# A change to a kernel

A Trainium2 kernel in raw Bass. Each change is traced through the code before it is run; then its result is given, and at the end why.

## The inputs

The reference program's inputs, by name, type and shape:

~~~text
x: float32 [32, 64, 256]
ctx_512: float32 [32, 64, 64]
L0_attn_conv_w: float32 [256, 1, 4]
L0_attn_conv_b: float32 [256]
L0_attn_x_proj_w: float32 [160, 256]
L0_attn_dt_proj_w: float32 [256, 128]
L0_attn_dt_proj_b: float32 [256]
L0_attn_A_log: float32 [256, 16]
L0_attn_D_param: float32 [256]
L0_xattn_Wq: float32 [2048, 256]
L0_xattn_w_kc_q: float32 [16, 128, 192]
L0_xattn_w_kc_kv: float32 [16, 128, 64]
L0_xattn_W_qr: float32 [16, 192, 64]
L0_xattn_W_kr: float32 [16, 64, 64]
L0_xattn_Wo: float32 [256, 2048]
L0_ffn_gate_w: float32 [8, 256]
L0_ffn_w1: float32 [8, 256, 176]
L0_ffn_w2: float32 [8, 176, 256]
L0_ffn_w3: float32 [8, 256, 176]
L0_ffn_sw1: float32 [256, 176]
L0_ffn_sw2: float32 [176, 256]
L0_ffn_sw3: float32 [256, 176]
~~~

## The kernel

This version passes the check below. Parts that the changes do not touch are left out, as marked.

~~~python
import numpy as np
import concourse.bass as bass
import concourse.mybir as mybir
from contextlib import ExitStack
P = 128
D = 256
KD = D // P
T_ALL, SEQ = 2048, 64
GT = 512
NG = T_ALL // GT
TT = GT // P
NB = GT // SEQ
NBP = NB // 2
NS, RANK, TAPS = 16, 128, 4
H, DC, DQ, R = 16, 64, 192, 64
HP = H // 2
QT = 2 * DQ // P
E, HID = 8, 176
MT = -(-((E + 1) * HID) // P)
RING = 3
LOG_FLOOR = 1e-38
EPS = 1e-5
UNITS = [0, 0, 0, 0, 0, 2, 2, 2] + [1, 1, 1, 0, 1, 1, 0, 1, 1, 0, 1, 1, 1]
TAIL_AT = (1, 5)
assert len(UNITS) == HP + MT and sum(UNITS) == NS
def states(step, ahead):
    first = sum(UNITS[:step])
    return range(first, first + UNITS[step]) if ahead else range(0)
LN_PARTS = (1, 1, 2)
def ln_var(k):
    return 2 * TT // LN_PARTS[k] + 2
def ln_out(k):
    return 3 * TT // LN_PARTS[k] + 6
CONV_N = KD * TAPS
SP_M, SP_DT, SP_N = 1, 12, 13
SMALL = 1 / 64
SPLIT_N = 4
UNIT_N = 4
TAIL_YT, TAIL_X1, TAIL_N = 2, 4, 4
KV_N = 5
PROD_N = 2 * QT
SM_MAX, SM_N = 1, 2
POOL_ADDS = (5, 10, 14)
DOWN_LAG = 6
GATE_N = 29
FFN_N = 2
def before(g, per, s, depth):
    return g * per + max(0, s + 1 - depth)
CREDIT = {"sync": {"out_done": 16},
          "tensor": dict.fromkeys(["pe_hu", "pe_ctx", "pe_sc", "pe_w2", "pe_qp", "pe_at", "pe_comb",
                                   "pe_qb"], 1),
          "scalar": dict.fromkeys(["act_g", "act_hq", "act_b", "act_c"], 1),
          "gpsimd": dict.fromkeys(["pool_at", "pool_act", "pool_hc", "kv"], 1),
          "vector": dict.fromkeys(["x2_ready", "ffn", "unit", "tail", "y_add"], 1)}
CREDIT_OF = {name: c for names in CREDIT.values() for name, c in names.items()}
class Sems(dict):
    def at(self, name, n):
        return self[name], n + CREDIT_OF.get(name, 0)
class Steps:
    def __init__(self, eng, s, name, per):
        self.eng, self.s, self.name, self.per, self.k, self.base = eng, s, name, per, 0, 0
    def start(self, round_):
        assert self.k in (0, self.per), (self.k, self.per)
        self.base, self.k = round_ * self.per, 0
        return self
    def mark(self, instruction):
        self.k += 1
        instruction.then_inc(self.s[self.name], 1)
    def at(self, k):
        return self.s.at(self.name, self.base + k)
    def link(self, instruction):
        self.mark(instruction)
        self.eng.wait_ge(*self.at(self.k))
def build(nc, a, out):
    f32, bf16 = mybir.dt.float32, mybir.dt.bfloat16
    ALU, ACT, AX = mybir.AluOpType, mybir.ActivationFunctionType, mybir.AxisListType
    ctx = ExitStack()
    with ctx:
        def sb(name, shape, dt=f32):
            return ctx.enter_context(nc.sbuf_tensor(name, shape, dt))
        def sem(name):
            return ctx.enter_context(nc.semaphore(name))
        ident = sb("ident", [P, P])
        sel_bc = sb("sel_bc", [96, 2 * NS, P], bf16)
        sel_comb = sb("sel_comb", [96, MT, P], bf16)
# ... lines 86 to 93 left out
        dtw = sb("dtw", [RANK, D])
        gate_w = sb("gate_w", [P, KD, E])
        prio = sb("prio", [P, E])
        minus_half = sb("minus_half", [P, TT])
        wf = sb("wf", [P, KD, H * DQ])
        n_mat = sb("n_mat", [P, HP, 2, 4, DC])
        u_mat = sb("u_mat", [P, HP, D])
        w2 = sb("w2", [P, MT, D])
        w13 = sb("w13", [P, RING, 2, KD, P])
        x_raw = sb("x_raw", [P, TT, D])
        x1 = sb("x1", [P, TT, D])
        x2 = sb("x2", [P, TT, D])
        ln_stats = [sb(f"ln_stats{k}", [P, TT, 6]) for k in range(3)]
        ln_mv = [sb(f"ln_mv{k}", [P, TT, 2]) for k in range(3)]
        ln_s = [sb(f"ln_s{k}", [P, 3, TT]) for k in range(3)]
        conv_in = sb("conv_in", [P, KD, NB, SEQ + TAPS - 1])
        xc = sb("xc", [P, KD, GT])
# ... lines 111 to 138 left out
        at = [0]
# ... lines 140 to 160 left out
        x3t = part(KD * GT).rearrange("p (k n) -> p k n", k=KD)
        th_f = part(2 * GT).rearrange("p (k n) -> p k n", k=2)
        xn3 = region[:, 0:TT * D].rearrange("p (t d) -> p t d", t=TT)
# ... lines 164 to 168 left out
        comb_t = sb("comb_t", [96, GT], bf16)
        bank = [ctx.enter_context(nc.psum_tensor(f"bank{i}", [P, GT], f32)) for i in range(8)]
        px, y_ps = bank[0], [bank[1], bank[2]]
        q_ps, r2, r3 = [bank[3], bank[4], bank[5]], bank[6], bank[7]
        hu_ps = [bank[3], bank[4], bank[5]]
        x3_ps = [bank[5], bank[6]]
# ... lines 175 to 186 left out
        LN_SEM = [("ln1", "pow1"), ("ln2", "pow2"), ("ln3", "pow3")]
        @block.sync
        def _(sp):
            for name, c in CREDIT["sync"].items():
                sp.sem_inc(s[name], c)
            def load(name, dst, src):
                sp.dma_start(dst, src).then_inc(s[name], 16)
            def load_x(g):
                sp.wait_ge(*s.at("tail", g * TAIL_N))
                load("ld_x", x_raw[:, :, :], a["x"][bass.ds(g * GT, GT), :].rearrange("(n p) d -> p n d", p=P))
            def load_ctx(g):
                sp.wait_ge(*s.at("kv", g * KV_N))
                src = a["ctx"][bass.ds(g * GT, GT), :].rearrange("(b l) d -> l b d", l=SEQ)
                for dup in range(2):
                    load("ld_c", kr[dup * SEQ:(dup + 1) * SEQ, :, :], src)
            def stream_w13(g):
                for m in range(MT):
                    sp.wait_ge(*s.at("pe_hu", before(g, MT, m, RING)))
                    load(f"ld_w13_{m % RING}", w13[:, m % RING], a["w13"][m])
            load_x(0)
# ... lines 207 to 229 left out
            def store(g):
                sp.wait_ge(*s.at("x2_ready", (g + 1) * 4))
                sp.dma_start(out[bass.ds(g * GT, GT), :].rearrange("(n p) d -> p n d", p=P),
                             x2[:, :, :]).then_inc(s["out_done"], 16)
# ... lines 234 to 242 left out
        def _(pool):
# ... lines 244 to 256 left out
            def rstd(k, g):
                dve_sem, pool_sem = LN_SEM[k]
                for part_ in range(LN_PARTS[k]):
                    ts = slice(part_ * TT // LN_PARTS[k], (part_ + 1) * TT // LN_PARTS[k])
                    pool.wait_ge(*s.at(dve_sem, (g * LN_PARTS[k] + part_) * ln_out(k) + ln_var(k)))
                    nc.gpsimd.tensor_tensor(ln_s[k][:, 1, ts], ln_s[k][:, 0, ts], minus_half[:, ts],
                                            ALU.pow).then_inc(s[pool_sem], 1)
# ... lines 264 to 278 left out
            def unit(g, n):
                pool.wait_ge(*s.at("unit", (g * NS + n) * UNIT_N + 4))
                pool.wait_ge(*s.at("act_c", g * NS + n + 1))
                if n:
                    pool.wait_ge(*s.at("y_add", g * (NS - 1) + n - 1))
                else:
                    pool.wait_ge(*s.at("tail", g * TAIL_N))
                c = c_sb[:, n % 2:n % 2 + 1, :].to_broadcast([P, KD, GT])
                nc.gpsimd.tensor_tensor(hc[:, :, :] if n else y[:, :, :], h[:, :, :], c,
                                        ALU.mult).then_inc(s["pool_hc"], 1)
                if n in POOL_ADDS:
                    pool.wait_ge(*s.at("pool_hc", g * NS + n + 1))
                    nc.gpsimd.tensor_tensor(y[:, :, :], y[:, :, :], hc[:, :, :], ALU.add).then_inc(s["y_add"], 1)
            def norm(g, p):
                n = g * HP + p
                pool.wait_ge(*s.at("softmax", n * SM_N + SM_N))
                pool.wait_ge(*s.at("pe_at", n))
                inv = sm_s[:, 2, :].unsqueeze(2).to_broadcast([P, NB, SEQ])
                nc.gpsimd.tensor_tensor(sh, ex, inv, ALU.mult).then_inc(s["pool_at"], 1)
            def ffn_tile(g, m):
                n = g * MT + m
                pool.wait_ge(*s.at("ffn", (n + 1) * FFN_N))
                pool.wait_ge(*s.at("act_g", n + 1))
                nc.gpsimd.tensor_tensor(act_h[:, m, :], th_f[:, m % 2, :], gw[:, m % 2, :],
                                        ALU.mult).then_inc(s["pool_act"], 1)
# ... lines 304 to 328 left out
        def _(act):
            for name, c in CREDIT["scalar"].items():
                act.sem_inc(s[name], c)
            def evict(dst, src, name):
                nc.scalar.activation(dst, src, ACT.Copy).then_inc(s[name], 1)
            act.wait_ge(*s.at("ld_mix", 7 * 16))
            nc.scalar.activation(a_neg[:, :, :], a_neg[:, :, :], ACT.Exp).then_inc(s["a_ready"], 1)
            def front_conv_in(g):
                act.wait_ge(*s.at("pe_x1t", g + 1))
                for k in range(KD):
                    evict(conv_in[:, k, :, TAPS - 1:], y_ps[k][:, :].rearrange("p (b t) -> p b t", b=NB),
                          "act_conv_in")
            def front_tanh(g):
                act.wait_ge(*s.at("conv", (g + 1) * CONV_N))
                nc.scalar.activation(th_c, acc[:, :, :], ACT.Tanh).then_inc(s["act_tanh"], 1)
            def front_proj(g):
                act.wait_ge(*s.at("pe_proj", 2 * g + 1))
                evict(dt_raw, px[:, :], "act_dt_raw")
                act.wait_ge(*s.at("pe_proj", 2 * g + 2))
                evict(bc_hi[:, :], y_ps[0][0:96, :], "act_bc_hi")
                evict(bc_parts[0:32, :], y_ps[0][0:32, :], "act_bc_part")
            def front_z(g):
                act.wait_ge(*s.at("pe_z", g + 1))
                for k in range(KD):
                    nc.scalar.activation(zs[:, k, :], y_ps[k][:, :], ACT.Identity,
                                         bias=dt_b[:, k:k + 1]).then_inc(s["act_z"], 1)
            def front_log(g):
                act.wait_ge(*s.at("softplus", g * SP_N + SP_M))
                nc.scalar.activation(sp_e[:, :, :], sp_e[:, :, :], ACT.Exp).then_inc(s["act_e"], 1)
                act.wait_ge(*s.at("act_e", g + 1))
                nc.scalar.activation(sp_ln[:, :, :], sp_e[:, :, :], ACT.Ln, bias=1.0).then_inc(s["act_ln"], 1)
            def decay(g, n):
                act.wait_ge(*s.at("unit", before(g, NS, n, 2) * UNIT_N))
                act.wait_ge(*s.at("softplus", g * SP_N + SP_DT))
                for k in range(KD):
                    dst = da[:, n % 2, k, :].rearrange("p (b t) -> p b t", b=NB)[:, :, 1:]
                    src = dt_[:, k, :].rearrange("p (b t) -> p b t", b=NB)[:, :, 1:]
                    nc.scalar.activation(dst, src, ACT.Exp, scale=a_neg[:, k, n:n + 1]).then_inc(s["act_da"], 1)
            def take_b(g, n):
                act.wait_ge(*s.at("pe_b", g * NS + n + 1))
                act.wait_ge(*s.at("unit", before(g, NS, n, 2) * UNIT_N))
                evict(b_sb[:, n % 2, :], y_ps[0][:, :], "act_b")
            def take_c(g, n):
                act.wait_ge(*s.at("pe_c", g * NS + n + 1))
                act.wait_ge(*s.at("pool_hc", before(g, NS, n, 2)))
                evict(c_sb[:, n % 2, :], px[:, :], "act_c")
            def fetch(g, n):
                take_b(g, n)
                decay(g, n)
                take_c(g, n)
            def tail_hq(g):
                act.wait_ge(*s.at("pe_x2t", g + 1))
                act.wait_ge(*s.at("pe_qb", g * HP * QT))
                for k in range(KD):
                    evict(hq[:, k, :], tail_ps[k][:, :], "act_hq")
            def keys(g):
                act.wait_ge(*s.at("pe_kv", g + 1))
                act.wait_ge(*s.at("pe_sc", g * HP))
                for k, b in enumerate((q_ps[1], r3)):
                    evict(kb[:, 4 * k:4 * k + 4, :], b[:, :].rearrange("p (b c) -> p b c", c=P), "act_kb")
            def pair_qp(g, p):
                n = g * HP + p
                act.wait_ge(*s.at("pe_qp", n + 1))
                act.wait_ge(*s.at("pe_sc", n))
                evict(qp, r2[:, :], "act_qp")
            def pair_at(g, p):
                n = g * HP + p
                act.wait_ge(*s.at("pe_at", n + 1))
                act.wait_ge(*s.at("pe_ctx", n))
                evict(at_t, r3[:, :].rearrange("p (b s) -> p b s", b=NBP), "act_at")
            def pair_exp(g, p):
                n = g * HP + p
# ... lines 401 to 406 left out
            def pair_ctx(g, p):
                n = g * HP + p
                act.wait_ge(*s.at("pe_ctx", n + 1))
                if p == 0:
                    act.wait_ge(*s.at("pe_w2", g))
                evict(ctx_t[:, p, :], r3[:, :], "act_ctx")
            def ffn_tile(g, m):
                n = g * MT + m
                act.wait_ge(*s.at("pe_hu", n + 1))
                act.wait_ge(*s.at("pool_act", before(g, MT, m, 2)))
                nc.scalar.activation(th_f[:, m % 2, :], hu_ps[2 * m % 3][:, :], ACT.Tanh,
                                     scale=0.5).then_inc(s["act_tf"], 1)
            def ffn_gate(g, m):
                n = g * MT + m
                act.wait_ge(*s.at("pe_g", n + 1))
                act.wait_ge(*s.at("pool_act", before(g, MT, m, 2)))
                evict(gw[:, m % 2, :], r3[:, :], "act_g")
            act.wait_ge(*s.at("a_ready", 1))
            nc.scalar.mul(a_neg[:, :, :], a_neg[:, :, :], -1.0).then_inc(s["a_ready"], 1)
            act.wait_ge(*s.at("a_ready", 2))
            front_conv_in(0)
            front_tanh(0)
            front_proj(0)
            front_z(0)
            front_log(0)
            def fold_query(hd):
                act.wait_ge(*s.at("pe_prep1", hd + 1))
                for k in range(KD):
                    evict(wf[:, k, hd * DQ:(hd + 1) * DQ], bank[3 + hd % 2][:, k * DQ:(k + 1) * DQ], "prep1_out")
            def fold_pair(p):
                act.wait_ge(*s.at("pe_prep2", p + 1))
                for c in range(2):
                    src = bank[3 + 2 * c + p % 2][:, 0:4 * DC].rearrange("p (b d) -> p b d", b=4)
                    evict(n_mat[:, p, c, 0:4:3, :], src[:, 0:4:3, :], "prep2_out")
                    for b, rows in ((1, slice(0, SEQ)), (2, slice(SEQ, P))):
                        evict(n_mat[rows, p, c, b, :], src[rows, b, :], "prep2_out")
                act.wait_ge(*s.at("pe_prep3", p + 1))
                evict(u_mat[:, p, :], bank[7][:, 0:D], "prep3_out")
            act.wait_ge(*s.at("mem_set", 8))
            fetch(0, 0)
            for n in range(NS):
                if n < NS // 4:
                    for hd in range(4 * n, 4 * n + 4):
                        fold_query(hd)
                if n >= NS // 2:
                    fold_pair(n - NS // 2)
                if n + 1 < NS:
                    fetch(0, n + 1)
            tail_hq(0)
            keys(0)
            def body(g, ahead):
                for p in range(HP):
                    now = states(p, ahead)
                    pair_qp(g, p)
                    if ahead and p == 1:
                        front_tanh(g + 1)
                    if ahead and p == 2:
                        front_proj(g + 1)
                    if ahead and p == 3:
                        front_z(g + 1)
                    for n in now[:1]:
                        take_b(g + 1, n)
                    if p:
                        pair_at(g, p - 1)
                    for n in now[:1]:
                        take_c(g + 1, n)
                    pair_exp(g, p)
                    if ahead and p == 0:
                        front_conv_in(g + 1)
                    for n in now[:1]:
                        decay(g + 1, n)
                    for n in now[1:]:
                        take_b(g + 1, n)
                    if p:
                        pair_ctx(g, p - 1)
                    for n in now[1:]:
                        take_c(g + 1, n)
                        decay(g + 1, n)
                    if ahead and p == 3:
                        front_log(g + 1)
                pair_at(g, HP - 1)
                pair_ctx(g, HP - 1)
                act.wait_ge(*s.at("pe_x3t", 2 * g + 2))
                for k in range(KD):
                    evict(x3t[:, k, :], x3_ps[k][:, :], "act_x3t")
                act.wait_ge(*s.at("pe_logit", g + 1))
                nc.scalar.activation(gt[0][:, :, :], r3[:, 0:TT * E].rearrange("p (t e) -> p t e", e=E),
                                     ACT.Exp, scale=-1.0).then_inc(s["act_ge"], 1)
                for m in range(MT):
                    now = states(HP + m, ahead)
                    for n in now:
                        take_b(g + 1, n)
                    ffn_tile(g, m)
                    if m == 1:
                        act.wait_ge(*s.at("pe_comb", g + 1))
                        evict(comb_t[:, :], r3[0:96, :], "act_comb")
                    if m:
                        ffn_gate(g, m - 1)
                    for n in now:
                        take_c(g + 1, n)
                        decay(g + 1, n)
                ffn_gate(g, MT - 1)
                if ahead:
                    tail_hq(g + 1)
                    keys(g + 1)
            with act.Fori(0, NG - 1) as i:
                body(i, True)
            body(NG - 1, False)
        @block.vector
        def _(dve):
            for name, c in CREDIT["vector"].items():
                dve.sem_inc(s[name], c)
            V = nc.vector
            dve.wait_ge(*s.at("ld_mix", 7 * 16))
            V.tensor_scalar(conv_w[:, :, :], conv_w[:, :, :], 0.5, None, ALU.mult).then_inc(s["conv_scaled"], 1)
            V.tensor_scalar(conv_b, conv_b, 0.5, None, ALU.mult).then_inc(s["conv_scaled"], 1)
            dve.wait_ge(*s.at("conv_scaled", 2))
            dve.wait_ge(*s.at("mem_set", 8))
            ln = [Steps(dve, s, LN_SEM[k][0], ln_out(k)) for k in range(3)]
            def layernorm(k, g, x, xn, part_=0):
                st, mv, w = ln_stats[k], ln_mv[k], ln_s[k]
                n = g * LN_PARTS[k] + part_
                tiles = range(part_ * TT // LN_PARTS[k], (part_ + 1) * TT // LN_PARTS[k])
                ts = slice(tiles[0], tiles[-1] + 1)
                step = ln[k].start(n)
                for t in tiles:
                    step.mark(V.bn_stats(st[:, t, :], x[:, t, :]))
                dve.wait_ge(*step.at(len(tiles)))
                step.mark(V.memset(w[:, 2, ts], 0.0))
                for t in tiles:
                    step.mark(V.bn_aggr(mv[:, t, :], st[:, t, :]))
                dve.wait_ge(*step.at(2 * len(tiles) + 1))
                step.mark(V.tensor_scalar(w[:, 0, ts], mv[:, ts, 1], EPS, None, ALU.add))
                dve.wait_ge(*s.at(LN_SEM[k][1], n + 1))
                step.link(V.tensor_tensor(w[:, 2, ts], w[:, 1, ts], w[:, 1, ts], ALU.mult))
                step.link(V.tensor_tensor(w[:, 2, ts], w[:, 2, ts], w[:, 0, ts], ALU.mult))
                step.link(V.tensor_scalar(w[:, 2, ts], w[:, 2, ts], -0.5, 1.5, ALU.mult, ALU.add))
                step.link(V.tensor_tensor(w[:, 1, ts], w[:, 2, ts], w[:, 1, ts], ALU.mult))
                for t in tiles:
                    step.mark(V.tensor_scalar(xn[:, t, :], x[:, t, :], mv[:, t, 0:1], w[:, 1, t:t + 1],
                                              ALU.subtract, ALU.mult))
            def front_ln(g):
                dve.wait_ge(*s.at("ld_x", (g + 1) * 16))
                layernorm(0, g, x_raw, xn1)
# ... lines 551 to 565 left out
            def front_silu(g):
                dve.wait_ge(*s.at("act_tanh", g + 1))
                V.scalar_tensor_tensor(out=xc[:, :, :], in0=th_c, scalar=1.0, in1=acc[:, :, :],
                                       op0=ALU.add, op1=ALU.mult).then_inc(s["xc_ready"], 1)
# ... lines 570 to 579 left out
            def front_abs(g):
                soft.start(g)
                dve.wait_ge(*s.at("act_z", (g + 1) * KD))
                soft.mark(V.scalar_tensor_tensor(out=sp_e[:, :, :], in0=zs, scalar=-1.0, in1=zs,
                                                 op0=ALU.mult, op1=ALU.min))
# ... lines 585 to 607 left out
            def add_y(g, n):
                if n and n not in POOL_ADDS:
                    dve.wait_ge(*s.at("pool_hc", g * NS + n + 1))
                    dve.wait_ge(*s.at("y_add", g * (NS - 1) + n - 1))
                    V.tensor_tensor(y[:, :, :], y[:, :, :], hc[:, :, :], ALU.add).then_inc(s["y_add"], 1)
            def unit(g, n):
                steps.start(g * NS + n)
                dve.wait_ge(*s.at("act_b", g * NS + n + 1))
                b = b_sb[:, n % 2:n % 2 + 1, :].to_broadcast([P, KD, GT])
                steps.mark(V.tensor_tensor(v[:, :, :], u[:, :, :], b, ALU.mult))
                dve.wait_ge(*s.at("act_da", (g * NS + n + 1) * KD))
                d3 = da[:, n % 2].rearrange("p k (b t) -> p (k b) t", b=NB)[:, :, 1:]
                steps.mark(V.tensor_scalar(d3, d3, LOG_FLOOR, None, ALU.max))
                dve.wait_ge(*steps.at(1))
                steps.mark(V.tensor_scalar(v[:, :, :], v[:, :, :], LOG_FLOOR, None, ALU.max))
                if n:
                    add_y(g, n - 1)
                dve.wait_ge(*steps.at(3))
                dve.wait_ge(*s.at("pool_hc", before(g, NS, n, 1)))
                steps.link(V.tensor_tensor_scan(h[:, :, :].rearrange("p k t -> p (k t)"),
                                                da[:, n % 2].rearrange("p k t -> p (k t)"),
                                                v[:, :, :].rearrange("p k t -> p (k t)"),
                                                0.0, ALU.mult, ALU.add))
# ... lines 631 to 663 left out
            def softmax_inv(g, p):
                n = g * HP + p
                dve.wait_ge(*s.at("act_ex", (n + 1) * NB))
                dve.wait_ge(*s.at("pool_at", n))
                sm.mark(V.reciprocal(sm_s[:, 2, :], sm_s[:, 1, :]))
            gate = Steps(dve, s, "gate", GATE_N)
            def route(g):
                gate.start(g)
                tiny = lambda k: g_s[:, k, :]
                wide = lambda k: g_s[:, k, :].unsqueeze(2).to_broadcast([P, TT, E])
                pr = prio[:, :].unsqueeze(1).to_broadcast([P, TT, E])
                step, tt = gate.link, V.tensor_tensor
                dve.wait_ge(*s.at("act_ge", g + 1))
                step(V.tensor_scalar(gt[1][:, :, :], gt[0][:, :, :], 1.0, None, ALU.add))
                step(V.reciprocal(gt[2][:, :, :], gt[1][:, :, :]))
                left = gt[2]
                for k, hot in ((0, gt[3]), (1, gt[4])):
                    step(V.tensor_reduce(tiny(k), left[:, :, :], axis=AX.X, op=ALU.max))
                    step(tt(hot[:, :, :], left[:, :, :], wide(k), ALU.is_equal))
                    step(tt(hot[:, :, :], hot[:, :, :], pr, ALU.mult))
                    step(V.tensor_reduce(tiny(2), hot[:, :, :], axis=AX.X, op=ALU.max))
                    step(tt(hot[:, :, :], hot[:, :, :], wide(2), ALU.is_equal))
                    if k == 0:
                        step(V.scalar_tensor_tensor(out=gt[5][:, :, :], in0=hot[:, :, :], scalar=-2.0,
                                                    in1=left[:, :, :], op0=ALU.mult, op1=ALU.add))
                        left = gt[5]
                step(tt(tiny(3), tiny(0), tiny(1), ALU.add))
                step(V.tensor_scalar(tiny(3), tiny(3), 1e-20, None, ALU.add))
                step(V.reciprocal(tiny(4), tiny(3)))
                for k in range(2):
                    step(tt(tiny(5 + k), tiny(k), tiny(4), ALU.mult))
                    step(V.tensor_scalar(tiny(5 + k), tiny(5 + k), 1.25, None, ALU.mult))
                    step(tt(gt[3 + k][:, :, :], gt[3 + k][:, :, :], wide(5 + k), ALU.mult))
                step(tt(gt[6][:, :, :], gt[3][:, :, :], gt[4][:, :, :], ALU.add))
                step(V.tensor_copy(g_bf[:, 0], gt[6][:, :, :]))
                step(tt(gt[1][:, :, :], gt[6][:, :, :], g_bf[:, 0], ALU.subtract))
                dve.wait_ge(*s.at("pe_comb", g))
                gate_hi = V.tensor_copy(comb[:, :, 0:E], g_bf[:, 0])
                gate.mark(gate_hi)
                gate.link(V.tensor_copy(g_bf[:, 1], gt[1][:, :, :]))
                return tt
            def route_parts(g):
                gate.mark(V.tensor_copy(comb[:, :, 32:32 + E], g_bf[:, 1]))
                gate.mark(V.tensor_tensor(comb[:, :, 64:64 + E], gt[1][:, :, :], g_bf[:, 1], ALU.subtract))
            f = Steps(dve, s, "ffn", FFN_N)
            def ffn_tile(g, m):
                f.start(g * MT + m)
                dve.wait_ge(*s.at("act_tf", g * MT + m + 1))
                hb, ub = hu_ps[2 * m % 3], hu_ps[(2 * m + 1) % 3]
                th = th_f[:, m % 2, :]
                f.link(V.scalar_tensor_tensor(out=th, in0=th, scalar=1.0, in1=hb[:, :], op0=ALU.add, op1=ALU.mult))
                f.mark(V.tensor_tensor(th, th, ub[:, :], ALU.mult))
# ... lines 716 to 725 left out
            def body(g, ahead):
# ... lines 727 to 729 left out
                for p in range(HP):
                    softmax_max(g, p)
                    if p + 1 < HP:
                        products(g, p + 1)
                    if ahead and p == 1:
                        front_silu(g + 1)
                    if ahead and p == 2:
                        front_split(g + 1)
                    if ahead and p == 3:
                        front_abs(g + 1)
                    if ahead and p == 4:
                        front_log1p(g + 1)
                    softmax_inv(g, p)
                    if ahead and p == 0:
                        front_conv(g + 1)
                    if ahead and p == 4:
                        front_dt(g + 1)
                    for n in states(p, ahead):
                        unit(g + 1, n)
                dve.wait_ge(*s.at("out_done", g * 16))
                for j in range(2):
                    dve.wait_ge(*s.at("pe_wo", 2 * g + j + 1))
                    V.tensor_tensor(x2[:, 2 * j:2 * j + 2, :], x1[:, 2 * j:2 * j + 2, :],
                                    q_ps[j][:, :].rearrange("p (t d) -> p t d", t=2),
                                    ALU.add).then_inc(s["x2_ready"], 1)
                    dve.wait_ge(*s.at("x2_ready", g * 4 + j + 1))
                    layernorm(2, g, x2, xn3, j)
                route(g)
                route_parts(g)
                for m in range(MT):
                    ffn_tile(g, m)
                    for n in states(HP + m, ahead):
                        unit(g + 1, n)
                if ahead:
                    tail(g + 1)
                dve.wait_ge(*s.at("pe_w2", g + 1))
                for j, b in enumerate(w2_ps):
                    V.tensor_tensor(x2[:, 2 * j:2 * j + 2, :], x2[:, 2 * j:2 * j + 2, :],
                                    b[:, :].rearrange("p (t d) -> p t d", t=2), ALU.add).then_inc(s["x2_ready"], 1)
            with dve.Fori(0, NG - 1) as i:
                body(i, True)
            body(NG - 1, False)
        @block.tensor
        def _(pe):
            for name, c in CREDIT["tensor"].items():
                pe.sem_inc(s[name], c)
            mm = nc.tensor.matmul
            def group(b, pairs, name=None):
                for i_, (l, r) in enumerate(pairs):
                    last = mm(b, l, r, start=i_ == 0, stop=i_ == len(pairs) - 1)
                if name:
                    last.then_inc(s[name], 1)
            def to_channels(xn, banks, name, tiles=range(TT)):
                for k in range(KD):
                    for t in tiles:
                        last = nc.tensor.transpose(banks[k][:, t * P:(t + 1) * P], xn[:, t, k * P:(k + 1) * P],
                                                   ident[:, :])
                last.then_inc(s[name], 1)
            def front_x1t(g):
                pe.wait_ge(*s.at("ln1", (g + 1) * ln_out(0)))
                pe.wait_ge(*s.at("act_hq", g * KD))
                to_channels(xn1, y_ps, "pe_x1t")
            def front_proj(g):
                pe.wait_ge(*s.at("xc_ready", g + 1))
                pe.wait_ge(*s.at("act_conv_in", (g + 1) * KD))
                pe.wait_ge(*s.at("act_c", g * NS))
                group(px[:, :], [(xp_dt[:, k, :], xc[:, k, :]) for k in range(KD)], "pe_proj")
                group(y_ps[0][0:96, :], [(xp_bc[:, k, :], xc[:, k, :]) for k in range(KD)], "pe_proj")
            def front_z(g):
                pe.wait_ge(*s.at("act_dt_raw", g + 1))
                pe.wait_ge(*s.at("act_bc_part", g + 1))
                pe.wait_ge(*s.at("bc_split", g * SPLIT_N + 1))
                for k in range(KD):
                    group(y_ps[k][:, :], [(dtw[:, k * P:(k + 1) * P], dt_raw)], "pe_z" if k == KD - 1 else None)
            def send_b(g, n):
                if n == 0:
                    pe.wait_ge(*s.at("bc_split", (g + 1) * SPLIT_N))
                    pe.wait_ge(*s.at("act_z", (g + 1) * KD))
                pe.wait_ge(*s.at("act_b", g * NS + n))
                group(y_ps[0][:, :], [(sel_bc[:, n, :], bc_parts[:, :])], "pe_b")
            def send_c(g, n):
                if n == 0:
                    pe.wait_ge(*s.at("act_dt_raw", g + 1))
                pe.wait_ge(*s.at("act_c", g * NS + n))
                group(px[:, :], [(sel_bc[:, NS + n, :], bc_parts[:, :])], "pe_c")
            def tail_yt(g):
                pe.wait_ge(*s.at("tail", g * TAIL_N + TAIL_YT))
                for t in range(TT):
                    for k in range(KD):
                        at_ = (t % 2) * D + k * P
                        last = nc.tensor.transpose(tail_ps[t // 2][:, at_:at_ + P], yt[:, k, t * P:(t + 1) * P],
                                                   ident[:, :])
                last.then_inc(s["pe_yt"], 1)
            def tail_x2t(g):
                pe.wait_ge(*s.at("ln2", (g + 1) * ln_out(1)))
                to_channels(xn2, tail_ps, "pe_x2t")
            def keys(g):
                pe.wait_ge(*s.at("kv", (g + 1) * KV_N))
                pe.wait_ge(*s.at("ffn", g * MT * FFN_N))
                pe.wait_ge(*s.at("act_g", g * MT))
                for b in range(NB):
                    last = nc.tensor.transpose((q_ps[1], r3)[b // 4][:, (b % 4) * P:(b % 4 + 1) * P], bd[:, b, :],
                                               ident[:, :])
                last.then_inc(s["pe_kv"], 1)
            def query(g, p):
                n = g * HP + p
                if p == 0:
                    pe.wait_ge(*s.at("act_hq", (g + 1) * KD))
                for t in range(QT):
                    if p == 0 and t == 1:
                        pe.wait_ge(*s.at("act_kb", 2 * g + 1))
                    if p:
                        pe.wait_ge(*s.at("prod_done", (n - 1) * PROD_N + 2 * t + 2))
                    c = (p * QT + t) * P
                    group(q_ps[t][:, :], [(wf[:, k, c:c + P], hq[:, k, :]) for k in range(KD)], "pe_qb")
            def latent_query(g, p):
                n = g * HP + p
                pe.wait_ge(*s.at("prod_done", (n + 1) * PROD_N))
                if p:
                    pe.wait_ge(*s.at("act_ex", n * NB))
                else:
                    pe.wait_ge(*s.at("x2_ready", g * 4))
                todo = [(t, c) for t in range(2) for c in range(2)]
                for i_, (t, c) in enumerate(todo):
                    for hd in range(2):
                        blk, tile = (t, t) if hd == 0 else (2 + t, 1 + t)
                        last = mm(r2[hd * DC:(hd + 1) * DC, :], n_mat[:, p, c, blk, :], prod[:, tile, c, :],
                                  start=i_ == 0, stop=i_ == len(todo) - 1)
                last.then_inc(s["pe_qp"], 1)
            def scores(g, p):
                n = g * HP + p
# ... lines 861 to 863 left out
                for bp in range(NBP):
                    for o in range(2):
                        b = 2 * bp + o
                        last = mm(r2[o * SEQ:(o + 1) * SEQ, bp * P:(bp + 1) * P], qp[:, b * SEQ:(b + 1) * SEQ],
                                  kb[:, b, :], start=bp == 0, stop=bp == NBP - 1, skip_group_check=True)
                last.then_inc(s["pe_sc"], 1)
            def weights_t(g, p):
                n = g * HP + p
                pe.wait_ge(*s.at("pool_at", n + 1))
                if p:
                    pe.wait_ge(*s.at("act_ctx", n))
                w = sh.rearrange("p (b h) l -> p b (h l)", b=NBP)
                for bp in range(NBP):
                    last = nc.tensor.transpose(r3[:, bp * P:(bp + 1) * P], w[:, bp, :], ident[:, :])
                last.then_inc(s["pe_at"], 1)
            def context(g, p):
                n = g * HP + p
                pe.wait_ge(*s.at("act_at", n + 1))
                for b in range(NB):
                    last = mm(r3[:, b * SEQ:(b + 1) * SEQ], bd[:, b, :],
                              at_t[:, b // 2, (b % 2) * SEQ:(b % 2 + 1) * SEQ],
                              start=b == 0, stop=b == NB - 1, skip_group_check=True)
                last.then_inc(s["pe_ctx"], 1)
            def project(g, p, j):
                pe.wait_ge(*s.at("act_ctx", g * HP + p + 1))
                if p == 0:
                    pe.wait_ge(*s.at("prod_done", (g + 1) * HP * PROD_N))
                for t in (2 * j, 2 * j + 1):
                    last = mm(q_ps[j][:, (t % 2) * D:(t % 2 + 1) * D], ctx_t[:, p, t * P:(t + 1) * P],
                              u_mat[:, p, :], start=p == 0 and t % 2 == 0, stop=p == HP - 1,
                              skip_group_check=True)
                if p == HP - 1:
                    last.then_inc(s["pe_wo"], 1)
            def ffn_up(g, m, w):
                slot = m % RING
                pe.wait_ge(*s.at(f"ld_w13_{slot}", (g * len(range(slot, MT, RING)) + m // RING + 1) * 16))
                if m == 0:
                    pe.wait_ge(*s.at("act_x3t", (g + 1) * KD))
                j = 2 * m + w
                if j >= 3:
                    last_m, last_w = divmod(j - 3, 2)
                    pe.wait_ge(*s.at("ffn", (g * MT + last_m) * FFN_N + last_w + 1))
                group(hu_ps[j % 3][:, :], [(w13[:, m % RING, w, k, :], x3t[:, k, :]) for k in range(KD)],
                      "pe_hu" if w else None)
            def ffn_gate(g, m):
                n = g * MT + m
                if m:
                    pe.wait_ge(*s.at("act_g", n))
                else:
                    pe.wait_ge(*s.at("act_comb", g + 1))
                group(r3[:, :], [(sel_comb[:, m, :], comb_t[:, :])], "pe_g")
            def ffn_down(g, m, ahead):
                n = g * MT + m
                pe.wait_ge(*s.at("pool_act", n + 1))
                if m == 0:
                    pe.wait_ge(*s.at("act_x3t", (g + 1) * KD))
                    if ahead:
                        pe.wait_ge(*s.at("act_z", (g + 2) * KD))
                for t in range(TT):
                    last = mm(w2_ps[t // 2][:, (t % 2) * D:(t % 2 + 1) * D], act_h[:, m, t * P:(t + 1) * P],
                              w2[:, m, :], start=m == 0 and t % 2 == 0, stop=m == MT - 1, skip_group_check=True)
                if m == MT - 1:
                    last.then_inc(s["pe_w2"], 1)
            pe.wait_ge(*s.at("ld_const", 96))
            pe.wait_ge(*s.at("ld_mix", 7 * 16))
            front_x1t(0)
            front_proj(0)
            front_z(0)
            def fold_query(hd):
                if hd >= 2:
                    pe.wait_ge(*s.at("prep1_out", (hd - 1) * KD))
                for k in range(KD):
                    last = mm(bank[3 + hd % 2][:, k * DQ:(k + 1) * DQ], wq_in[:, hd, k * P:(k + 1) * P],
                              wkq_in[:, hd, :], start=k == 0, stop=k == KD - 1, skip_group_check=True)
                last.then_inc(s["pe_prep1"], 1)
            def fold_pair(p):
                pe.wait_ge(*s.at("prep1_out", H * KD))
                if p >= 2:
                    pe.wait_ge(*s.at("prep2_out", (p - 1) * 6))
                for c in range(2):
                    rows = slice(c * R, (c + 1) * R)
                    wqr = wqr_in[rows, 2 * p:2 * p + 2, :].rearrange("p h q -> p (h q)")
                    for blk, (tile, hd) in enumerate(((0, 0), (1, 0), (1, 1), (2, 1))):
                        last = mm(bank[3 + 2 * c + p % 2][:, blk * DC:(blk + 1) * DC],
                                  wqr[:, tile * P:(tile + 1) * P], wkr_in[rows, 2 * p + hd, :],
                                  start=blk == 0, stop=blk == 3, skip_group_check=True)
                last.then_inc(s["pe_prep2"], 1)
                if p >= 1:
                    pe.wait_ge(*s.at("prep3_out", p))
                for hd in range(2):
                    last = mm(bank[7][hd * DC:(hd + 1) * DC, 0:D], wkv_in[:, 2 * p + hd, :],
                              wo_in[:, 2 * p + hd, :], start=True, stop=True)
                last.then_inc(s["pe_prep3"], 1)
            send_b(0, 0)
            send_c(0, 0)
            pe.wait_ge(*s.at("ld_prep1", 32))
            for n in range(NS):
                if n < NS // 4:
                    for hd in range(4 * n, 4 * n + 4):
                        fold_query(hd)
                if n == NS // 2:
                    pe.wait_ge(*s.at("ld_prep2", 5 * 16))
                if n >= NS // 2:
                    fold_pair(n - NS // 2)
                if n + 1 < NS:
                    send_b(0, n + 1)
                    send_c(0, n + 1)
            tail_yt(0)
            tail_x2t(0)
            pe.wait_ge(*s.at("prep2_out", HP * 6))
            pe.wait_ge(*s.at("prep3_out", HP))
            pe.wait_ge(*s.at("ld_w2", 16))
            keys(0)
            def body(g, ahead):
                query(g, 0)
                for p in range(HP):
                    now = states(p, ahead)
                    latent_query(g, p)
                    for n in now[:1]:
                        send_b(g + 1, n)
                    if p:
                        weights_t(g, p - 1)
                    scores(g, p)
                    for n in now[:1]:
                        send_c(g + 1, n)
                    if ahead and p == 0:
                        front_x1t(g + 1)
                    if p + 1 < HP:
                        query(g, p + 1)
                    if ahead and p == 1:
                        front_proj(g + 1)
                    if ahead and p == 2:
                        front_z(g + 1)
                    for n in now[1:]:
                        send_b(g + 1, n)
                    if p:
                        context(g, p - 1)
                    for n in now[1:]:
                        send_c(g + 1, n)
                for p in range(HP - 1):
                    project(g, p, 0)
                weights_t(g, HP - 1)
                context(g, HP - 1)
                project(g, HP - 1, 0)
                for p in range(HP):
                    project(g, p, 1)
                for j in range(2):
                    pe.wait_ge(*s.at("ln3", (g * 2 + j + 1) * ln_out(2)))
                    to_channels(xn3, x3_ps, "pe_x3t", (2 * j, 2 * j + 1))
                pe.wait_ge(*s.at("act_x3t", (g + 1) * KD))
                for t in range(TT):
                    for k in range(KD):
                        last = mm(r3[:, t * E:(t + 1) * E], x3t[:, k, t * P:(t + 1) * P], gate_w[:, k, :],
                                  start=(t, k) == (0, 0), stop=(t, k) == (TT - 1, KD - 1), skip_group_check=True)
                last.then_inc(s["pe_logit"], 1)
                for m in range(MT):
                    now = states(HP + m, ahead)
                    ffn_up(g, m, 0)
                    for n in now:
                        send_b(g + 1, n)
                    ffn_up(g, m, 1)
                    if m == 1:
                        pe.wait_ge(*s.at("gate", (g + 1) * GATE_N))
                        for t in range(TT):
                            last = nc.tensor.transpose(r3[0:96, t * P:(t + 1) * P], comb[:, t, :], ident[:, :])
                        last.then_inc(s["pe_comb"], 1)
                    if m:
                        ffn_gate(g, m - 1)
                    for n in now:
                        send_c(g + 1, n)
                    if m >= DOWN_LAG:
                        ffn_down(g, m - DOWN_LAG, ahead)
                ffn_gate(g, MT - 1)
                for m in range(MT - DOWN_LAG, MT):
                    if ahead and m == MT - DOWN_LAG + TAIL_AT[0]:
                        tail_yt(g + 1)
                    if ahead and m == MT - DOWN_LAG + TAIL_AT[1]:
                        tail_x2t(g + 1)
                    ffn_down(g, m, ahead)
                if ahead:
                    keys(g + 1)
            with pe.Fori(0, NG - 1) as i:
                body(i, True)
            body(NG - 1, False)
def rope_table(length, dim):
    inv = (1.0 / 10000.0 ** (np.arange(0, dim, 2, dtype=np.float32) / dim)).astype(np.float32)
    f = np.arange(length, dtype=np.float32)[:, None] * inv[None, :]
    return np.repeat(np.sin(f), 2, axis=-1), np.repeat(np.cos(f), 2, axis=-1)
def constants():
    sin_q, cos_q = rope_table(SEQ, DQ)
    sin_k, cos_k = rope_table(SEQ, DC)
    j = np.arange(QT * P) % DQ
    half = DQ // 2
    sin_t = (sin_q[:, (j + half) % DQ] * np.where(j < half, 1.0, -1.0)).T
    rope_q = np.stack([cos_q[:, j].T, sin_t]).reshape(2, QT, P, SEQ).transpose(2, 0, 1, 3)
    sign = np.where(np.arange(DC) < DC // 2, -1.0, 1.0)
    rope_k = np.tile(np.stack([cos_k, sin_k * sign], axis=1), (2, 1, 1))
# ... lines 1061 to 1068 left out
    return {"ident": np.eye(P, dtype=f32), "rope_q": rope_q.astype(f32), "rope_k": rope_k.astype(f32),
            "sel_bc": sel_bc.astype(np.dtype("bfloat16")),
            "sel_comb": sel_comb.reshape(96, MT, P).astype(np.dtype("bfloat16")),
            "prio": np.tile(np.arange(E, 0, -1, dtype=f32), (P, 1))}
def laid_out(x, ctx_512, L0_attn_conv_w, L0_attn_conv_b, L0_attn_x_proj_w, L0_attn_dt_proj_w, L0_attn_dt_proj_b,
# ... lines 1074 to 1077 left out
    def halves(w):
        return n(w).reshape(KD, P, -1).transpose(1, 0, 2)
# ... lines 1080 to 1082 left out
    def packed(w, sw):
        cols = np.concatenate([n(w).transpose(1, 0, 2).reshape(D, E * HID), n(sw),
                               np.zeros((D, pad), np.float32)], axis=1)
        return cols.reshape(KD, P, MT, P).transpose(2, 1, 0, 3)
    w2 = np.concatenate([n(L0_ffn_w2).reshape(E * HID, D), n(L0_ffn_sw2), np.zeros((pad, D), np.float32)])
    qr = n(L0_xattn_W_qr).transpose(2, 0, 1)
    return {
# ... lines 1090 to 1098 left out
        "wqr": np.concatenate([qr, np.roll(qr, -(DQ // 2), axis=2)]),
        "gate_w": halves(n(L0_ffn_gate_w).T), "w2": w2.reshape(MT, P, D).transpose(1, 0, 2),
        "w13": np.stack([packed(L0_ffn_w1, L0_ffn_sw1), packed(L0_ffn_w3, L0_ffn_sw3)], axis=2),
    }
def kernel(**inputs):
# ... lines 1104 to 1107 left out
    aps = {k[3:]: nc.dram_tensor(k, v.shape, mybir.dt.from_np(v.dtype), kind="ExternalInput").ap()
           for k, v in arrays.items()}
    out = nc.dram_tensor("out", (T_ALL, D), mybir.dt.float32, kind="ExternalOutput").ap()
# ... lines 1111 to 1114 left out
~~~

## The check

Each version is built for the chip and then run in the instruction-level simulator with its race detector on. The run must end, and the outputs must be finite and agree with the reference within bounds. A version can fail by a data race, a semaphore race, a deadlock, NaN or inf, wrong values, a read of memory that it has not written, or a refusal by the build. The simulator fills memory that was never written with NaN and refuses most reads of bytes that still belong to an earlier tile. The race detector takes semaphore waits and drains, with what follows from them, as order. Queue order serves between TensorE's matmuls and transposes, except in the row-tile case below; on another engine it does not order a compute instruction's write after an earlier compute instruction's read, whatever the distance. It also counts as data races, when nothing orders them, two engines on one PSUM bank and 32-partition quadrant, reads included; two matmuls from different row tiles of one tiling mode into one bank and quadrant; and two Pool instructions in which different Q7 cores both read or both write the same 16 partitions, the cores being counted from each operand's start partition. A wait on an engine's compute instruction covers its earlier compute instructions. Most reads of SBUF or PSUM bytes last written under another tensor's name are refused, padding included.

## Change 1, to the kernel above

~~~diff
--- before.py
+++ after.py
@@ -22,6 +22,7 @@
 EPS = 1e-5
 UNITS = [0, 0, 0, 0, 0, 2, 2, 2] + [1, 1, 1, 0, 1, 1, 0, 1, 1, 0, 1, 1, 1]
 TAIL_AT = (1, 5)
+X3_EARLY = 3
 assert len(UNITS) == HP + MT and sum(UNITS) == NS
 def states(step, ahead):
     first = sum(UNITS[:step])
@@ -462,8 +463,6 @@
                         front_tanh(g + 1)
                     if ahead and p == 2:
                         front_proj(g + 1)
-                    if ahead and p == 3:
-                        front_z(g + 1)
                     for n in now[:1]:
                         take_b(g + 1, n)
                     if p:
@@ -482,25 +481,29 @@
                     for n in now[1:]:
                         take_c(g + 1, n)
                         decay(g + 1, n)
+                    if ahead and p == 2:
+                        front_z(g + 1)
                     if ahead and p == 3:
                         front_log(g + 1)
                 pair_at(g, HP - 1)
                 pair_ctx(g, HP - 1)
-                act.wait_ge(*s.at("pe_x3t", 2 * g + 2))
-                for k in range(KD):
-                    evict(x3t[:, k, :], x3_ps[k][:, :], "act_x3t")
+                for j in range(2):
+                    act.wait_ge(*s.at("pe_x3t", 2 * g + j + 1))
+                    evict(x3t[:, :, j * GT // 2:(j + 1) * GT // 2],
+                          x3_ps[j][:, :].rearrange("p (k n) -> p k n", k=KD), "act_x3t")
                 act.wait_ge(*s.at("pe_logit", g + 1))
                 nc.scalar.activation(gt[0][:, :, :], r3[:, 0:TT * E].rearrange("p (t e) -> p t e", e=E),
                                      ACT.Exp, scale=-1.0).then_inc(s["act_ge"], 1)
                 for m in range(MT):
                     now = states(HP + m, ahead)
+                    if m == 2:
+                        act.wait_ge(*s.at("pe_comb", g + 1))
+                        evict(comb_t[:, :], r3[0:96, :], "act_comb")
+                        ffn_gate(g, 0)
                     for n in now:
                         take_b(g + 1, n)
                     ffn_tile(g, m)
-                    if m == 1:
-                        act.wait_ge(*s.at("pe_comb", g + 1))
-                        evict(comb_t[:, :], r3[0:96, :], "act_comb")
-                    if m:
+                    if m >= 2:
                         ffn_gate(g, m - 1)
                     for n in now:
                         take_c(g + 1, n)
@@ -754,10 +757,11 @@
                                     ALU.add).then_inc(s["x2_ready"], 1)
                     dve.wait_ge(*s.at("x2_ready", g * 4 + j + 1))
                     layernorm(2, g, x2, xn3, j)
-                route(g)
-                route_parts(g)
                 for m in range(MT):
                     ffn_tile(g, m)
+                    if m == 0:
+                        route(g)
+                        route_parts(g)
                     for n in states(HP + m, ahead):
                         unit(g + 1, n)
                 if ahead:
@@ -894,17 +898,42 @@
                               skip_group_check=True)
                 if p == HP - 1:
                     last.then_inc(s["pe_wo"], 1)
+            def half_up(g, m, w, j):
+                slot, use = m % RING, 2 * m + w
+                pe.wait_ge(*s.at(f"ld_w13_{slot}", (g * len(range(slot, MT, RING)) + m // RING + 1) * 16))
+                pe.wait_ge(*s.at("act_x3t", 2 * g + j + 1))
+                if use < 2:
+                    pe.wait_ge(*s.at("x2_ready", g * 4 + use + 1))
+                for k in range(KD):
+                    cols = slice(j * GT // 2, (j + 1) * GT // 2)
+                    last = mm(hu_ps[use % 3][:, cols], w13[:, slot, w, k, :], x3t[:, k, cols],
+                              start=(j, k) == (0, 0), stop=(j, k) == (1, KD - 1), skip_group_check=True)
+                if w and j:
+                    last.then_inc(s["pe_hu"], 1)
             def ffn_up(g, m, w):
-                slot = m % RING
+                slot, use = m % RING, 2 * m + w
                 pe.wait_ge(*s.at(f"ld_w13_{slot}", (g * len(range(slot, MT, RING)) + m // RING + 1) * 16))
-                if m == 0:
-                    pe.wait_ge(*s.at("act_x3t", (g + 1) * KD))
-                j = 2 * m + w
-                if j >= 3:
-                    last_m, last_w = divmod(j - 3, 2)
-                    pe.wait_ge(*s.at("ffn", (g * MT + last_m) * FFN_N + last_w + 1))
-                group(hu_ps[j % 3][:, :], [(w13[:, m % RING, w, k, :], x3t[:, k, :]) for k in range(KD)],
+                last_m, last_w = divmod(use - 3, 2)
+                pe.wait_ge(*s.at("ffn", (g * MT + last_m) * FFN_N + last_w + 1))
+                group(hu_ps[use % 3][:, :], [(w13[:, slot, w, k, :], x3t[:, k, :]) for k in range(KD)],
                       "pe_hu" if w else None)
+            def x3_rows(g, j):
+                pe.wait_ge(*s.at("ln3", (g * 2 + j + 1) * ln_out(2)))
+                for k in range(KD):
+                    for t in range(2):
+                        at_ = (2 * k + t) * P
+                        last = nc.tensor.transpose(x3_ps[j][:, at_:at_ + P], xn3[:, 2 * j + t, k * P:(k + 1) * P],
+                                                   ident[:, :])
+                last.then_inc(s["pe_x3t"], 1)
+            def logits(g, j):
+                pe.wait_ge(*s.at("act_x3t", 2 * g + j + 1))
+                pe.wait_ge(*s.at("act_ctx", (g + 1) * HP))
+                for t in (2 * j, 2 * j + 1):
+                    for k in range(KD):
+                        last = mm(r3[:, t * E:(t + 1) * E], x3t[:, k, t * P:(t + 1) * P], gate_w[:, k, :],
+                                  start=(t, k) == (0, 0), stop=(t, k) == (TT - 1, KD - 1), skip_group_check=True)
+                if j:
+                    last.then_inc(s["pe_logit"], 1)
             def ffn_gate(g, m):
                 n = g * MT + m
                 if m:
@@ -916,7 +945,7 @@
                 n = g * MT + m
                 pe.wait_ge(*s.at("pool_act", n + 1))
                 if m == 0:
-                    pe.wait_ge(*s.at("act_x3t", (g + 1) * KD))
+                    pe.wait_ge(*s.at("act_x3t", 2 * g + 2))
                     if ahead:
                         pe.wait_ge(*s.at("act_z", (g + 2) * KD))
                 for t in range(TT):
@@ -979,6 +1008,8 @@
                 for p in range(HP):
                     now = states(p, ahead)
                     latent_query(g, p)
+                    if ahead and p == 2:
+                        front_proj(g + 1)
                     for n in now[:1]:
                         send_b(g + 1, n)
                     if p:
@@ -990,14 +1021,12 @@
                         front_x1t(g + 1)
                     if p + 1 < HP:
                         query(g, p + 1)
-                    if ahead and p == 1:
-                        front_proj(g + 1)
-                    if ahead and p == 2:
-                        front_z(g + 1)
                     for n in now[1:]:
                         send_b(g + 1, n)
                     if p:
                         context(g, p - 1)
+                    if ahead and p == 2:
+                        front_z(g + 1)
                     for n in now[1:]:
                         send_c(g + 1, n)
                 for p in range(HP - 1):
@@ -1006,28 +1035,32 @@
                 context(g, HP - 1)
                 project(g, HP - 1, 0)
                 for p in range(HP):
+                    if p == HP - X3_EARLY:
+                        x3_rows(g, 0)
                     project(g, p, 1)
-                for j in range(2):
-                    pe.wait_ge(*s.at("ln3", (g * 2 + j + 1) * ln_out(2)))
-                    to_channels(xn3, x3_ps, "pe_x3t", (2 * j, 2 * j + 1))
-                pe.wait_ge(*s.at("act_x3t", (g + 1) * KD))
-                for t in range(TT):
-                    for k in range(KD):
-                        last = mm(r3[:, t * E:(t + 1) * E], x3t[:, k, t * P:(t + 1) * P], gate_w[:, k, :],
-                                  start=(t, k) == (0, 0), stop=(t, k) == (TT - 1, KD - 1), skip_group_check=True)
-                last.then_inc(s["pe_logit"], 1)
+                logits(g, 0)
+                first = ((0, 0), (0, 1), (1, 0))
+                for m, w in first:
+                    half_up(g, m, w, 0)
+                x3_rows(g, 1)
+                logits(g, 1)
+                for m, w in first:
+                    half_up(g, m, w, 1)
                 for m in range(MT):
                     now = states(HP + m, ahead)
-                    ffn_up(g, m, 0)
-                    for n in now:
-                        send_b(g + 1, n)
-                    ffn_up(g, m, 1)
-                    if m == 1:
+                    if m == 2:
                         pe.wait_ge(*s.at("gate", (g + 1) * GATE_N))
                         for t in range(TT):
                             last = nc.tensor.transpose(r3[0:96, t * P:(t + 1) * P], comb[:, t, :], ident[:, :])
                         last.then_inc(s["pe_comb"], 1)
+                        ffn_gate(g, 0)
+                    if m >= 2:
+                        ffn_up(g, m, 0)
+                    for n in now:
+                        send_b(g + 1, n)
                     if m:
+                        ffn_up(g, m, 1)
+                    if m >= 2:
                         ffn_gate(g, m - 1)
                     for n in now:
                         send_c(g + 1, n)
~~~

### Trace

**1. Hunks in order.**
- Constant `X3_EARLY = 3`.
- ACT: `front_z(g + 1)` moves from p=3 (after `pair_qp`) to the end of p=2 (zs, banks 1 and 2).
- ACT: x3t is evicted by token half, one `act_x3t` per half. The comb eviction and `ffn_gate(g, 0)` move to the head of m=2.
- DVE: `route`/`route_parts` move behind `ffn_tile(g, 0)`.
- PE: new `half_up` (banks 3, 4, 5, w13 slots 0 and 1), shortened `ffn_up`, new `x3_rows` (banks 5, 6) and `logits` (bank 7).
- PE: `ffn_down` now spells its wait `2 * g + 2`. `front_proj` moves to p=2 after `latent_query`, and `front_z` to p=2 after `context`.
- PE tail of attention: `x3_rows(g, 0)` sits among `project(g, p, 1)`. Comb transposes move to m=2.

**2. Front moves: can PE and ACT block each other?** At p=2, PE runs latent_query(2), front_proj, weights_t(1), scores(2), query(3), context(1), front_z. ACT runs pair_qp(2), front_proj, pair_at(1), pair_exp(2), pair_ctx(1), front_z.
PE's front_proj needs `xc_ready`, which DVE raises at p=1 right after products(2). That in turn needs ACT's front_tanh at p=1. Both come before anything PE issues after front_proj.
PE's front_z waits `bc_split` step 1. DVE's front_split comes after products(3), which needs query(3), and query(3) is ahead of front_z. ACT's pair_ctx(1) needs context(1), also ahead. No cycle appears.

**3. Do banks 1 and 2 stay safe there?** front_z overwrites bank 1 only after `act_dt_raw`, `act_bc_part` and `bc_split`. front_split's body is left out, but those waits are unchanged. DVE's front_abs still waits `act_z`, so zs arriving earlier does not let it run too soon. ACT's front_log stays at p=3.

**4. x3_rows(g, 0) at p=5 of `project(g, p, 1)`.** HP−X3_EARLY = 5. It waits for ln3 part 0, which needs `pe_wo` 2g+1. That comes from `project(g, HP - 1, 0)`, already issued, so no later project is needed.
Its target is bank 5, which was q_ps[2]. Its last DVE readers are the products, and project at p=0 waited `prod_done` for (g+1)*HP*PROD_N. project with j=1 writes bank 4, so ACT's read of bank 5 meets no PE write.

**5. Layout of the new transposes.** at_ = (2k+t)*128: k=0 gives 0 and 128, k=1 gives 256 and 384. ACT views the bank as "p (k n) -> p k n", so n is 256 wide, and writes `x3t[:, :, j*256:(j+1)*256]`. Token tile 2j+t lands in column (2j+t)*128. The mapping is right.
`act_x3t` still rises twice per group (KD was 2), so 2g+1 and 2g+2 match every waiter.

**6. x3_rows(g, 1) and bank 6.** The last readers of r2 are the softmax of pair 7. weights_t(7) waited `pool_at`, whose producer waited on softmax, and softmax_inv waited `act_ex`. Closed through that chain.

**7. logits split on bank 7.** `act_ctx` (g+1)*HP closes ACT's last read of r3. logits 0 opens with start at (0,0); logits 1 continues with start False. Between them PE writes only banks 3 to 6. By the Trainium skill's PSUM page, start clears the bits over the whole 2 KiB bank, so columns 16 to 31 are overwritten first and then accumulated.

**8. half_up, same question.** Use 0 is bank 3: start at (0,0) covers columns 0:256; half 1 finds clear bits in 256:512, overwrites with k=0 and adds with k=1. Each open group has its own bank (3, 4, 5).
Bank 3 was read by DVE's first x2 add: wait `x2_ready` 4g+1. Bank 4 by the second: wait 4g+2. Bank 5 held x3 rows: wait `act_x3t` 2g+1. x2_ready 4g+2 needs `pe_wo` 2g+2, and all projects are already issued. No deadlock.

**9. pe_hu and the ring.** half_up raises it only for (0,1) with j=1, hence once for m=0. ffn_up(1,1) raises m=1. Loading m=3 into slot 0 waits one pe_hu in the group, after all slot-0 reads. For MT=13 the last slot-0 user is m=12, and the next group waits (g+1)*13.

**10. ffn_up without its guard.** It is called first for use 3: divmod(0,2) = (0,0), wait ffn 26g+1, after DVE and ACT read bank 3. Use 4 waits 26g+2; use 5 waits 26g+3, after tile 1's first step. Use 25 gives (11,0). No call has use below 3.

**11. The later gate: does m=0..2 lock?** ACT m=0 takes unit 6, tanh 0. DVE does ffn_tile(0), route, unit 6. PE m=1 needs ffn step 1 only. ACT m=1 tanh needs pe_hu 13g+2, then take_c(7) needs six pool_hc of the next group, done in attention.
At m=2 PE waits gate, which DVE reached before unit 6. PE then transposes, ACT evicts comb, and PE's gate 0 waits `act_comb`. ACT's ffn_gate(0) precedes tanh 2, which waits one pool_act.
Pool's loop order is left out. If its ffn_tile(0) comes before unit 6, act_g 1 still arrives without unit 6: DVE unit 7 waits on it, but ffn_tile(1) is before unit 7. ACT's take_c(8) needs pool_hc seven, available after gate 0. No cycle in that order. If units precede ffn_tile, unit 6 needs only DVE, ACT and y_add work already shown reachable.

**12. Middle and last FFN trips.** At m=6, PE runs ffn_up(6,0), ffn_up(6,1), gate 5, then down 0, whose `act_x3t` wait is 2g+2. At m=12 ACT runs tanh 12 and gate 11, then gate 12. These orders match the unedited part. For ahead=False the front calls vanish on both engines.

**13. Bank 7 around comb.** The transposes wait gate; DVE's route waited `act_ge`, which is ACT's read of the logits. ACT's comb read precedes `act_comb`, then PE writes gate 0. Gate 1 waits `act_g`. All ordered.

**14. SBUF aliasing.** x3t half 0 is now written while PE still reads ctx_t for pairs 5 to 7 and xn3 tiles 2 and 3 are unread. xn3 is `region[:, 0:TT*D]` and x3t is `part(KD * GT)`. Does x3t share those bytes? Where `part` stands then, and where ctx_t lies, is in lines left out. Printed lines show no overlap, so this stays open.

**15. Legality.** ACT reads fp32 PSUM and writes SBUF with matching [P,2,256] views. Transposes and matmuls are full 128-row and land in one bank. All names used exist.

**16. Weighing.** No printed line gives a fault. The riskiest new access is x3t half 0 written early: its bank read is closed by `pe_x3t` 2g+1 and its consumers by `act_x3t`, while its placement in region is unseen. If it overlaps bytes of xn3 or ctx_t that PE has yet to read, a data race would come first. The forecast is a pass, held back by that placement.

Verdict before the run: it passes the check (chance of passing: 73 in 100).

### Result

The version passed the check.

## Why change 1 passed

A near version deadlocked:

~~~text
DeadlockException: Deadlock detected!
simulate(): machine quiescent with 8 timeline(s) still parked — deadlock:
  Core 0: ACT waits for PE, PE waits for ACT.
  The program has branches, so an instruction said to be still to come may never run.
  Core 0: ACT is stuck at I-5851 (FusedRegOps, just before kernel.py:334): pe_b (Sem135) is 24 and must be >= 25. PE I-4403 (Matmult, kernel.py:783) adds 1 on each pass of its loop, and PE is stuck in that loop at I-4740; 15 more instructions would add to it.
[cut]
~~~

From that version to this one:

~~~diff
--- before.py
+++ after.py
@@ -497,10 +497,10 @@
                 for m in range(MT):
                     now = states(HP + m, ahead)
-                    for n in now:
-                        take_b(g + 1, n)
                     if m == 2:
                         act.wait_ge(*s.at("pe_comb", g + 1))
                         evict(comb_t[:, :], r3[0:96, :], "act_comb")
                         ffn_gate(g, 0)
+                    for n in now:
+                        take_b(g + 1, n)
                     ffn_tile(g, m)
                     if m >= 2:
~~~

The fragile place is the head of m=2 in the FFN loops. `UNITS[HP + 2]` is 1, so state 8 falls there. PE transposes comb, then issues `ffn_gate(g, 0)`, which waits on `act_comb`. Only afterwards does it issue `send_b(g + 1, 8)`. ACT must therefore evict comb before it waits for that state's B row. The printed order does this: the `if m == 2:` block with `evict(comb_t[:, :], r3[0:96, :], "act_comb")` stands above `take_b(g + 1, n)`.

The near version had the two in the other order. Its ACT stopped on `pe_b` at 24, needing 25. For g=0, state 8 of group 1, `take_b` waits for 16 + 8 + 1 = 25, so the number fits exactly. PE, stuck inside the loop at I-4740, is likely at the `act_comb` wait in `ffn_gate(g, 0)`; the part of the message shown does not name it. ACT would raise `act_comb` only after its `take_b`, which closes the cycle.

The deciding rule comes from the code: each engine works through its waits in program order, so two engines that wait on each other must issue their paired steps in compatible order. The message shows the cycle ACT to PE to ACT.

The other early accesses close too: `act_x3t` and `x2_ready` guard banks 3 to 5, and the credit-free `act_ctx` guards bank 7.

On a chip. No chip run of this version is shown, and a pass in the simulator leaves that open.

The trace in hindsight. The forecast was right. Step 11 decided it: it placed comb, the `act_comb` wait and gate 0 before tanh 2. It never tested `take_b` of state 8, which PE sends only after gate 0, so the order that the near version got wrong was not named.

Two claims are false. Step 11: "PE m=1 needs ffn step 1 only". PE also waits there on `ld_w13_1`, and on `act_b` and `act_c` in `send_b` and `send_c` of state 7. Step 15: "Transposes and matmuls are full 128-row" holds for `x3_rows`, `logits` and `half_up`, but the moved comb transposes write `r3[0:96, ...]` and the moved `ffn_gate(g, 0)` contracts over the 96 rows of `sel_comb` and `comb_t`.

Step 6 rested partly on the left-out `softmax_max` and `pair_exp`, step 11 on Pool's unseen loop order. Step 14's placement doubt rested on the left-out `part`; the pass shows that the placement gives no data race in the simulator, and Pool's order no deadlock.

To carry over. When a step is moved between loop positions on two engines, list each engine's waits and increments in order within that iteration, including the unmoved neighbours such as `take_b`, and check that neither engine waits first for what the other issues only afterwards.
